# Softmax denominators in the attention phase: reciprocal and broadcast kept on chip with VectorE block transposes and SBUF-to-SBUF copies

A Trainium2 kernel in raw Bass for eight cores, reviewed for correctness before it was run.

## The reference

~~~python
import numpy as np
import jax
import jax.numpy as jnp
def _softmax(x, axis=-1):
    return jax.nn.softmax(x, axis=axis)
def _gelu(x):
    return jax.nn.gelu(x, approximate=True)
def _silu(x):
    return jax.nn.silu(x)
def _sigmoid(x):
    return jax.nn.sigmoid(x)
def _layernorm(x, axis=-1, eps=1e-5):
    m = jnp.mean(x, axis=axis, keepdims=True)
    v = jnp.var(x, axis=axis, keepdims=True)
    return (x - m) / jnp.sqrt(v + eps)
def _scatter_add(tgt, idx, src, axis=0):
    return tgt.at[idx].add(src)
def _segment_sum(src, seg, n):
    return jax.ops.segment_sum(src, seg, n)
kernel_name = 'mk_macaron_d1_jaxref_1024_b04e4e'
def setup_inputs(seed: int = 0):
    np.random.seed(seed)
    _w = jnp.asarray
    def _L0_attn_setup():
        import jax, jax.numpy as jnp
        import numpy as np
        B, S, D = (2, 2048, 1024)
        H = 16
        K = 21
        HD = D // H
        def _tisa_bias(amplitudes, sharpness, offsets, seq_len):
            rel = jnp.arange(-(seq_len - 1), seq_len, dtype=jnp.float32)
            d = rel[None, None, :] - offsets[:, :, None]
            scores = amplitudes[:, :, None] * jnp.exp(-jnp.abs(sharpness)[:, :, None] * d * d)
            scores = scores.sum(axis=1)
            idx = jnp.arange(seq_len)
            rel_idx = idx[None, :] - idx[:, None] + (seq_len - 1)
            return scores[:, rel_idx]
        key = jax.random.key(seed)
        ks = jax.random.split(key, 7)
        x = jax.random.normal(ks[0], (B, S, D), dtype=jnp.float32)
        w_in = jax.random.normal(ks[1], (D, 3 * D), dtype=jnp.float32) * (1.0 / np.sqrt(D))
        w_gate = jax.random.normal(ks[2], (D, 2 * D), dtype=jnp.float32) * (1.0 / np.sqrt(D))
        b_gate = jnp.zeros((2 * D,), dtype=jnp.float32)
        amplitudes = jax.random.normal(ks[3], (H, K), dtype=jnp.float32) * 0.1
        sharpness = jax.random.uniform(ks[4], (H, K), dtype=jnp.float32, minval=0.05, maxval=0.3)
        max_fv, min_fv = (S // 2, 5)
        offsets = jax.random.uniform(ks[5], (H, K), dtype=jnp.float32, minval=-float(max_fv), maxval=float(max_fv))
        return {'x': x, 'w_in': w_in, 'w_gate': w_gate, 'b_gate': b_gate, 'amplitudes': amplitudes, 'sharpness': sharpness, 'offsets': offsets}
    _L0_attn_in = _L0_attn_setup()
    def _L0_ffn_setup():
        import jax, jax.numpy as jnp
        import numpy as np
        HIDDEN = 1024
        N_ROUTED = 16
        N_SHARED = 2
        TOP_K = 2
        MID_R = HIDDEN // 4
        MID_S = HIDDEN // 2
        key = jax.random.key(seed)
        ks = jax.random.split(key, 8)
        s = 0.02
        return {'x': jax.random.normal(ks[0], (2, 1024, HIDDEN), dtype=jnp.float32), 'router_w': jax.random.normal(ks[1], (HIDDEN, N_ROUTED), dtype=jnp.float32) * s, 'wg_r': jax.random.normal(ks[2], (N_ROUTED, HIDDEN, MID_R), dtype=jnp.float32) * s, 'wu_r': jax.random.normal(ks[3], (N_ROUTED, HIDDEN, MID_R), dtype=jnp.float32) * s, 'wd_r': jax.random.normal(ks[4], (N_ROUTED, MID_R, HIDDEN), dtype=jnp.float32) * s, 'wg_s': jax.random.normal(ks[5], (N_SHARED, HIDDEN, MID_S), dtype=jnp.float32) * s, 'wu_s': jax.random.normal(ks[6], (N_SHARED, HIDDEN, MID_S), dtype=jnp.float32) * s, 'wd_s': jax.random.normal(ks[7], (N_SHARED, MID_S, HIDDEN), dtype=jnp.float32) * s}
    _L0_ffn_in = _L0_ffn_setup()
    _d = {
        "L0_attn_x": _L0_attn_in["x"],
        "L0_attn_w_in": _L0_attn_in["w_in"],
        "L0_attn_w_gate": _L0_attn_in["w_gate"],
        "L0_attn_b_gate": _L0_attn_in["b_gate"],
        "L0_attn_amplitudes": _L0_attn_in["amplitudes"],
        "L0_attn_sharpness": _L0_attn_in["sharpness"],
        "L0_attn_offsets": _L0_attn_in["offsets"],
        "L0_ffn_router_w": _L0_ffn_in["router_w"],
        "L0_ffn_wg_r": _L0_ffn_in["wg_r"],
        "L0_ffn_wu_r": _L0_ffn_in["wu_r"],
        "L0_ffn_wd_r": _L0_ffn_in["wd_r"],
        "L0_ffn_wg_s": _L0_ffn_in["wg_s"],
        "L0_ffn_wu_s": _L0_ffn_in["wu_s"],
        "L0_ffn_wd_s": _L0_ffn_in["wd_s"],
    }
    _x0 = _d["L0_attn_x"]
    _d["L0_attn_x"] = jax.random.normal(jax.random.fold_in(jax.random.key(seed), 1), (8, 2048, 1024), dtype=_x0.dtype)
    del _x0
    return _d
def reference(L0_attn_x, L0_attn_w_in, L0_attn_w_gate, L0_attn_b_gate, L0_attn_amplitudes, L0_attn_sharpness, L0_attn_offsets, L0_ffn_router_w, L0_ffn_wg_r, L0_ffn_wu_r, L0_ffn_wd_r, L0_ffn_wg_s, L0_ffn_wu_s, L0_ffn_wd_s):
    def _L0_attn_ref(x, w_in, w_gate, b_gate, amplitudes, sharpness, offsets):
        import jax, jax.numpy as jnp
        import numpy as np
        B, S, D = (2, 2048, 1024)
        H = 16
        K = 21
        HD = D // H
        def _tisa_bias(amplitudes, sharpness, offsets, seq_len):
            rel = jnp.arange(-(seq_len - 1), seq_len, dtype=jnp.float32)
            d = rel[None, None, :] - offsets[:, :, None]
            scores = amplitudes[:, :, None] * jnp.exp(-jnp.abs(sharpness)[:, :, None] * d * d)
            scores = scores.sum(axis=1)
            idx = jnp.arange(seq_len)
            rel_idx = idx[None, :] - idx[:, None] + (seq_len - 1)
            return scores[:, rel_idx]
        b, s, d = x.shape
        proj = x @ w_in
        k, v, q = jnp.split(proj, 3, axis=-1)
        def heads(t):
            return t.reshape(b, s, H, HD).transpose(0, 2, 1, 3)
        q, k, v = (heads(q), heads(k), heads(v))
        scale = 1.0 / jnp.sqrt(jnp.float32(HD))
        scores = jnp.einsum('bhqd,bhkd->bhqk', q, k) * scale
        scores = scores + _tisa_bias(amplitudes, sharpness, offsets, s)[None]
        weights = jax.nn.softmax(scores, axis=-1)
        attn = jnp.einsum('bhqk,bhkd->bhqd', weights, v)
        out = attn.transpose(0, 2, 1, 3).reshape(b, s, d)
        gated = out @ w_gate + b_gate
        a, g = jnp.split(gated, 2, axis=-1)
        return a * jax.nn.sigmoid(g)
    def _L0_ffn_ref(x, router_w, wg_r, wu_r, wd_r, wg_s, wu_s, wd_s):
        import jax, jax.numpy as jnp
        import numpy as np
        HIDDEN = 1024
        N_ROUTED = 16
        N_SHARED = 2
        TOP_K = 2
        MID_R = HIDDEN // 4
        MID_S = HIDDEN // 2
        orig_shape = x.shape
        flat = x.reshape(-1, orig_shape[-1])
        gs = jnp.einsum('td,ndm->tnm', flat, wg_s)
        us = jnp.einsum('td,ndm->tnm', flat, wu_s)
        out = jnp.einsum('tnm,nmd->td', jax.nn.silu(gs) * us, wd_s)
        logits = (flat @ router_w).astype(jnp.float32)
        probs = jax.nn.softmax(logits, axis=-1)
        weights, indices = jax.lax.top_k(probs, TOP_K)
        weights = weights / (weights.sum(axis=-1, keepdims=True) + 1e-09)
        weights = weights.astype(x.dtype)
        comb = jnp.sum(jax.nn.one_hot(indices, N_ROUTED, dtype=x.dtype) * weights[..., None], axis=1)
        g = jnp.einsum('td,edm->tem', flat, wg_r)
        u = jnp.einsum('td,edm->tem', flat, wu_r)
        h = jax.nn.silu(g) * u
        h = h * comb[:, :, None]
        out = out + jnp.einsum('tem,emd->td', h, wd_r)
        return out.reshape(orig_shape)
    x = L0_attn_x
    x = x + 0.5 * _L0_ffn_ref(_layernorm(x, axis=-1), L0_ffn_router_w, L0_ffn_wg_r, L0_ffn_wu_r, L0_ffn_wd_r, L0_ffn_wg_s, L0_ffn_wu_s, L0_ffn_wd_s)
    x = x + _L0_attn_ref(_layernorm(x, axis=-1), L0_attn_w_in, L0_attn_w_gate, L0_attn_b_gate, L0_attn_amplitudes, L0_attn_sharpness, L0_attn_offsets)
    x = x + 0.5 * _L0_ffn_ref(_layernorm(x, axis=-1), L0_ffn_router_w, L0_ffn_wg_r, L0_ffn_wu_r, L0_ffn_wd_r, L0_ffn_wg_s, L0_ffn_wu_s, L0_ffn_wd_s)
    return x
~~~

## The kernel before

This version passed the check below.

Parts that the change does not touch are left out, as marked.

~~~python
from contextlib import ExitStack
import numpy as np
import ml_dtypes
import concourse.bass as bass
import concourse.mybir as mybir
from concourse.bass_utils import run_bass_kernel_spmd
F32 = mybir.dt.float32
BF16 = mybir.dt.bfloat16
F16 = mybir.dt.float16
AF = mybir.ActivationFunctionType
ALU = mybir.AluOpType
AXX = mybir.AxisListType.X
S, DM, H, HD = 2048, 1024, 16, 64
NT, NDCH = S // 128, DM // 128
NE, NSH, MIDR, MIDS = 16, 2, 256, 512
TB, NTB = 512, S // 512
NU = NE + 2 * NSH
TAB = 2 * S - 1
NGRP = 8
NBLK = 47
NRING = 3
NXR = 5
EW = 4096
RP = 2048
WRC = 2 * NDCH * MIDR + 2 * DM
WSC = 2 * NDCH * MIDS + 4 * DM
CF_I128, CF_I47 = 0, 128
CF_REV = CF_I47 + NBLK
CF_K128 = CF_REV + 16
CF_L = CF_K128 + 15
CF_K3 = CF_L + 256
CF_TILE = CF_K3 + 5
CF_P = CF_TILE + 32
CFN = CF_P + 1
ENGS = ("tensor", "vector", "scalar", "sync", "gpsimd")
class Ph:
# ... lines 37 to 45 left out
    def op(self, eng, fn, inc=None, amt=1):
# ... lines 47 to 51 left out
        return ev
    def dma(self, eng, out, in_, inc, slow=False):
        return self.op(eng, lambda h, o=out, i=in_, s=slow: h.dma_start(
            out=o, in_=i, allow_slow_non_contiguous=s), inc=inc, amt=16)
    def drain(self, eng):
        self.items[eng].append(("o", lambda h: h.drain(), None, 1))
    def emit(self):
        with self.nc.Block() as block:
            for eng in ENGS:
# ... lines 61 to 63 left out
                def run(h, items=items):
                    waited = {}
                    pending = {}
                    def flush():
                        for sname in sorted(pending):
                            v = pending[sname]
                            if waited.get(sname, -1) < v:
                                h.wait_ge(self.sems[sname], v)
                                waited[sname] = v
# ... lines 73 to 86 left out
def load_value(h, name, ap, low, high):
    reg = h.alloc_register(name)
    h.reg_load(reg, ap)
    return reg, h.snap(reg, donate=True, min_val=low, max_val=high)
def free_registers(h, regs, first_id, end_id):
    for i in range(first_id, end_id):
# ... lines 93 to 101 left out
def build_nc():
    nc = bass.Bass("TRN2", target_bir_lowering=False)
    x_in = nc.dram_tensor("x", [S, DM], F32, kind="ExternalInput")
    w_in = nc.dram_tensor("w_in", [DM, 3 * DM], F32, kind="ExternalInput")
    w_gate = nc.dram_tensor("w_gate", [DM, 2 * DM], F32, kind="ExternalInput")
    b_gate = nc.dram_tensor("b_gate", [2 * DM], F32, kind="ExternalInput")
    prm_in = nc.dram_tensor("prm", [128, 9], F32, kind="ExternalInput")
    router_in = nc.dram_tensor("router_w", [DM, NE], F32, kind="ExternalInput")
    wr_pk = nc.dram_tensor("wr_pk", [NE, 128, WRC], F32, kind="ExternalInput")
    ws_pk = nc.dram_tensor("ws_pk", [NSH, 128, WSC], F32, kind="ExternalInput")
    cf_d = nc.dram_tensor("cf", [128, CFN], F32, kind="ExternalInput")
    cb_d = nc.dram_tensor("cb", [128, 256], BF16, kind="ExternalInput")
    identb_d = nc.dram_tensor("identb", [128, 128], BF16, kind="ExternalInput")
    idf32_d = nc.dram_tensor("idf32", [128, 128], F32, kind="ExternalInput")
    onesf_d = nc.dram_tensor("onesf", [128, 128], F32, kind="ExternalInput")
    ind2_d = nc.dram_tensor("ind2", [128, 2], BF16, kind="ExternalInput")
    reduc_d = nc.dram_tensor("reduc", [128, H], F32, kind="ExternalInput")
    relbc_d = nc.dram_tensor("relbc", [128, TAB], F32, kind="ExternalInput")
    out_d = nc.dram_tensor("out", [S, DM], F32, kind="ExternalOutput")
    etab_d = nc.dram_tensor("etab_scr", [H, TAB], F16)
    rbc_d = nc.dram_tensor("rbc_scr", [2, 1024], F32)
    sel_d = nc.dram_tensor("sel", [128, 2], F32, kind="ExternalInput")
    wrb_d = nc.dram_tensor("wrb_scr", [NE, 128, WRC], BF16)
    wsb_d = nc.dram_tensor("wsb_scr", [NSH, 128, WSC], BF16)
    h_d = nc.dram_tensor("h_scr", [S, DM], BF16)
    y_d = nc.dram_tensor("y_scr", [NBLK * 128, DM], F32)
    names = ["t", "v", "s", "g", "dx", "dk", "dga", "dpr", "dre", "did", "det", "dqm", "dkm", "dwg", "dcv"]
    names += [f"de{i}" for i in range(8)]
    names += [f"dwi{i}" for i in range(3)]
    names += [f"{k}{i}" for k in ("dra", "drb") for i in range(2)]
    names += [f"{k}{i}" for k in ("dsg", "dsd") for i in range(2)]
    names += [f"dh{i}" for i in range(7)]
    names += [f"{k}{i}" for k in ("drl", "dxx", "do") for i in range(4)]
    names += [f"dp{i}_{j}" for i in range(NRING) for j in range(2)]
    names += [f"dw{i}_{j}_{k}" for i in range(3) for j in range(2)
              for k in range(3)]
    names += [f"dxr{i}" for i in range(NXR)]
    names += [f"dy{i}" for i in range(2)]
    names += [f"dc{i}" for i in range(8)]
    cnt = {k: 0 for k in names}
    with ExitStack() as octx:
        sems = {n: octx.enter_context(nc.semaphore(n)) for n in cnt}
        def SB(ctx, name, shape, dt):
            return ctx.enter_context(nc.sbuf_tensor(name, shape, dt))
        def PS(ctx, name, shape, dt):
            return ctx.enter_context(nc.psum_tensor(name, shape, dt))
        xt = SB(octx, "xt", [128, NT * DM], F32)
        hf = SB(octx, "hf", [128, NDCH * S], BF16)
        identb = SB(octx, "identb_s", [128, 128], BF16)
        idf32 = SB(octx, "idf32_s", [128, 128], F32)
        onesf = SB(octx, "onesf_s", [128, 128], F32)
        sel = SB(octx, "sel_s", [128, 2], F32)
        ind2 = SB(octx, "ind2_s", [128, 2], BF16)
        rw_im = SB(octx, "rw_im", [128, NDCH * NE], BF16)
        def tev():
            return ("t", cnt["t"])
        def vev():
            return ("v", cnt["v"])
        def sev():
            return ("s", cnt["s"])
        def blanket(ph):
            for e in ENGS:
                for k in ("dk", "dga", "det"):
                    if cnt[k]:
                        ph.wait(e, (k, cnt[k]))
        def ffn_phase(tag):
            with ExitStack() as ctx:
# ... lines 169 to 171 left out
                AX = [(1, 128)]
                def sb(name, cols, dt):
                    return SB(ctx, f"f{tag}_{name}", [128, cols], dt)
                ring = [sb(f"ring{k}", NRING * RP, BF16) for k in range(3)]
                wsg = sb("wsg", 2 * NDCH * MIDS, BF16)
# ... lines 177 to 233 left out
                def A(fn, *evs):
                    for e in evs:
                        ph.wait("scalar", e)
                    return ph.op("scalar", fn, inc="s")
                def T(fn, last=True):
                    return ph.op("tensor", fn, inc="t" if last else None)
                x_in_ev = [None] * 4
                ev_tab_out = None
                st_done = {}
                def group_stats(q4):
                    for t in range(q4 * 4, q4 * 4 + 4):
                        for hh in range(2):
                            ev = V(lambda h, t=t, hh=hh: h.bn_stats(
                                out=stats[:, t * 12 + hh * 6: t * 12 + hh * 6 + 6],
                                in_=xt[:, t * DM + hh * 512: t * DM + hh * 512 + 512]),
                                x_in_ev[q4])
                    return ev
                ev_tab_mm = None
                if first:
                    prm = sb("prm", 9, F32)
                    cpr = sb("cpr", 9, F32)
                    reduc = lg[:, 0:H]
                    ev_prm = ph.dma("sync", prm[:, :], prm_in[:, :], "dpr")
                    ev_red = ph.dma("sync", reduc, reduc_d[:, :], "dre")
                    ev_idb = ph.dma("sync", identb[:, :], identb_d[:, :], "did")
                    slot = [ring[i // 3][:, :].bitcast(F32)[
                        :, (i % 3) * 1024: (i % 3) * 1024 + 1024] for i in range(8)]
                    ev_rel = [None] * 4
                    def load_rel(i):
                        n = min(1024, TAB - 1024 * i)
                        ev_rel[i] = ph.dma("sync", slot[i][:, 0:n],
                                           relbc_d[:, 1024 * i: 1024 * i + n], f"drl{i}")
                    def load_x(i):
                        x_in_ev[i] = ph.dma(
                            "sync",
                            _ap(xt, i * 4 * DM, [(NT * DM, 128), (DM, 4), (1, DM)]),
                            _ap(x_in, i * 512 * DM, [(DM, 128), (128 * DM, 4), (1, DM)]),
                            f"dxx{i}")
                    load_rel(0)
                    load_rel(1)
                    load_x(0)
                    load_rel(2)
                    load_rel(3)
                    for i in range(1, 4):
                        load_x(i)
                    for dst, src in ((idf32, idf32_d), (onesf, onesf_d),
                                     (ind2, ind2_d), (sel, sel_d)):
                        ph.dma("sync", dst[:, :], src[:, :], "dk")
                    ph.wait("tensor", ev_red)
                    ph.wait("tensor", ev_idb)
                    ev_rw = ph.dma(
                        "gpsimd",
                        _ap(rw_im, 0, [(NDCH * NE, 128), (NE, NDCH), (1, NE)]),
                        _ap(router_in, 0, [(NE, 128), (128 * NE, NDCH), (1, NE)]),
                        "dga")
                    ph.wait("tensor", ev_rw)
                    V(lambda h: h.tensor_scalar(
                        out=cpr[:, 6:9], in0=prm[:, 6:9], scalar1=-1.0,
                        scalar2=None, op0=ALU.mult), ev_prm)
                    ev = A(lambda h: h.activation(
                        out=cpr[:, 0:3], in_=prm[:, 3:6], func=AF.Abs), ev_prm)
                    ev_cp = V(lambda h: h.tensor_scalar(
                        out=cpr[:, 3:6], in0=cpr[:, 0:3], scalar1=-1.0,
                        scalar2=None, op0=ALU.mult), ev)
                    etab16 = pbuf[:, :].bitcast(mybir.dt.float16)
                    ev_q = [None, None]
                    ev_ac = [None, None]
# ... lines 301 to 347 left out
                    for args in t_exp:
                        table_exp(*args)
                    ph.waits("sync", ev_pe)
                    ev_tab_out = ph.dma("sync", etab_d[:, :], etab16[0:16, 0:TAB], "det")
                ev_cf = [ph.dma("sync", cf[:, :], cf_d[:, :], "dx"),
# ... lines 353 to 379 left out
                def logits(t):
# ... lines 381 to 388 left out
                    return ev
                def group_scale(q4):
                    ev = st_done[q4] if q4 in st_done else group_stats(q4)
                    for t in range(q4 * 4, q4 * 4 + 4):
# ... lines 393 to 411 left out
                for q4 in range(4):
# ... lines 413 to 416 left out
                    for t in ts:
# ... lines 418 to 421 left out
                        ev_ap = A(lambda h, t=t, sl=sl: h.activation(
                            out=hst[sl], in_=xt[:, t * DM: t * DM + DM],
                            func=AF.Identity, bias=negmr[:, t: t + 1],
                            scale=rstd[:, t: t + 1]), ev_nm, ev_rs)
                        ph.wait("sync", ev_ap)
                        hd_ev.append(ph.dma("sync", h_d[t * 128: t * 128 + 128, :],
                                            hst[sl], f"dh{sl}"))
# ... lines 429 to 561 left out
                TE = [(16, 16), (1, 16)]
# ... lines 563 to 691 left out
                BE = [(16, NBLK), (1, 16)]
# ... lines 693 to 790 left out
                def gather(b):
                    ph.wait("gpsimd", ev_idx)
                    ph.wait("gpsimd", tr_ev.get(b - NXR))
                    xg_ev[b] = ph.op("gpsimd", lambda h: h.indirect_dma_start(
                        out=xr[b % NXR][:, :], out_offset=None, in_=h_d[:, :],
# ... lines 796 to 798 left out
                def transp(b):
                    ph.wait("tensor", xg_ev[b])
                    ph.wait("tensor", xT_ev.get(b - 1, ev_hf))
                    for c in range(NDCH):
                        ev = T(lambda h, c=c: h.transpose(
# ... lines 804 to 839 left out
                def block_g(b):
                    ph.wait("tensor", xT_ev[b])
                    if b < NRING:
                        ph.wait("tensor", ev_pre[b])
                    ph.waits("tensor", st_ev.get(b - 2, []))
                    ph.wait("tensor", hc_ev.get(b - 1, ev_pgfree[0]))
                    for c in range(NDCH):
                        ev = T(lambda h, c=c: h.matmul(
# ... lines 848 to 870 left out
                def block_d(b):
                    k = b % 2
                    ph.wait("tensor", hc_ev[b])
                    ph.wait("tensor", yc_ev.get(b - 1, ev_sl))
                    for hv in range(2):
                        for m in range(2):
# ... lines 877 to 884 left out
                    yc_ev[b] = A(lambda h: h.copy(out=yst[k][:, :], in_=pY[:, :]),
                                 ev, yd_ev.get(b - 2))
                    ph.wait("sync", yc_ev[b])
                    yd_ev[b] = ph.dma("sync", y_d[b * 128: b * 128 + 128, :],
                                      yst[k][:, :], f"dy{k}")
# ... lines 890 to 933 left out
                def cgather(j):
                    t, k = j // 2, j % 2
                    ph.wait("gpsimd", cd_ev.get(j - 8))
                    cg_ev[j] = ph.op("gpsimd", lambda h: h.indirect_dma_start(
                        out=yg[j % 8], out_offset=None, in_=y_d[:, :],
# ... lines 939 to 961 left out
                if not first:
                    for t in range(NT):
                        ph.wait("sync", x_ev[t])
                        if t % 4 == 3:
                            ev = ph.dma(
# ... lines 967 to 969 left out
                                _ap(xt, (t - 3) * DM,
                                    [(NT * DM, 128), (DM, 4), (1, DM)]), f"do{t // 4}")
                            out_ev.append(ev)
                    ph.waits("sync", out_ev)
                    ph.op("sync", lambda h: h.nop())
                ph.emit()
        def attn_phase():
            with ExitStack() as ctx:
                ph = Ph(nc, sems, cnt)
                blanket(ph)
                KQ = 7 * 1024
                def sb(name, cols, dt):
                    return SB(ctx, f"at_{name}", [128, cols], dt)
                af = sb("af", NDCH * S, BF16)
                kq = sb("kq", 2 * KQ, BF16)
                vt = sb("vt", 2 * S, BF16)
                ebuf = sb("e", 2 * EW, F16)
                wpart = [sb(f"w{k}", NDCH * 128, BF16) for k in range(3)]
                pexp = sb("pexp", 2 * 1024, BF16)
                pt = sb("pt", 4 * 1024, BF16)
                num_sb = sb("num", 512, F32)
                den_sb = sb("den", 512, F32)
                sq = sb("sq", 2 * 512, BF16)
                negmh = sb("ngm", 16, F32)
                m4 = sb("m4", 4, F32)
                v4 = sb("v4", 1, F32)
                d4 = sb("d4", 4, F32)
                b4 = sb("b4", 4, F32)
                nw = sb("nw", 8, F32)
                rr = sb("rr", 8, F32)
                on32 = sb("on", 32, BF16)
                stats = sb("st", NT * 12, F32)
                mv = sb("mv", NT * 2, F32)
                vtmp = sb("vt_", NT, F32)
                rstd = sb("rs", NT, F32)
                negmr = sb("nm", NT, F32)
                htb = [pt[:, i * DM: i * DM + DM] for i in range(4)]
                p_s = PS(ctx, "at_ps", [128, 2 * 1024], F32)
                p_n = PS(ctx, "at_pn", [128, 512], F32)
                p_d = PS(ctx, "at_pd", [128, 512], F32)
                p_f = PS(ctx, "at_pf", [128, 2 * 512], F32)
                def V(fn, *evs):
                    ph.waits("vector", evs)
                    return ph.op("vector", fn, inc="v")
                def A(fn, *evs):
                    ph.waits("scalar", evs)
                    return ph.op("scalar", fn, inc="s")
                def G(fn, *evs):
                    ph.waits("gpsimd", evs)
                    return ph.op("gpsimd", fn, inc="g")
                def T(fn, last=True):
                    return ph.op("tensor", fn, inc="t" if last else None)
                def D(eng, out, in_, inc, *evs):
                    ph.waits(eng, evs)
                    return ph.dma(eng, out, in_, inc)
                HWC = WRC // 2
                pieces = [(wsb_d, ws_pk, n, i) for n in range(NSH)
# ... lines 1027 to 1029 left out
                def convert_piece():
                    if pieces:
                        dst, src, n, i = pieces.pop(0)
                        ph.dma("gpsimd", dst[n, :, i * HWC: (i + 1) * HWC],
                               src[n, :, i * HWC: (i + 1) * HWC], "dcv")
                w_ev = {}
# ... lines 1036 to 1044 left out
                for part in range(3):
                    load_w(0, part)
                ev_on = V(lambda h: h.memset(on32[:, :], 1.0))
                e_ev = {}
                def load_e(g, j, ev):
                    n = min(512, 3968 - 512 * j)
                    e_ev[(g, j)] = D(
                        "sync", _ap(ebuf, 512 * j, [(2 * EW, 128), (EW, 2), (1, n)]),
                        _ap(etab_d, 2 * g * TAB + 512 * j,
                            [(1, 128), (TAB, 2), (1, n)]), f"de{j}", ev)
# ... lines 1055 to 1060 left out
                hf_ev = {}
                for q4 in range(4):
                    ts = range(q4 * 4, q4 * 4 + 4)
                    for t in ts:
                        for hh in range(2):
                            ev = V(lambda h, t=t, hh=hh: h.bn_stats(
                                out=stats[:, t * 12 + hh * 6: t * 12 + hh * 6 + 6],
                                in_=xt[:, t * DM + hh * 512: t * DM + hh * 512 + 512]))
                    for t in ts:
                        ev_mv = V(lambda h, t=t: h.bn_aggr(
                            out=mv[:, t * 2: t * 2 + 2],
                            in_=stats[:, t * 12: t * 12 + 12]), ev)
                    c4 = slice(q4 * 4, q4 * 4 + 4)
                    ev = V(lambda h, q4=q4, c4=c4: h.tensor_scalar(
                        out=vtmp[:, c4],
                        in0=_ap(mv, q4 * 8 + 1, [(NT * 2, 128), (2, 4)]),
                        scalar1=1e-5, scalar2=None, op0=ALU.add), ev_mv)
                    ev = V(lambda h, c4=c4: h.reciprocal(
                        out=vtmp[:, c4], in_=vtmp[:, c4]), ev)
                    ev_rs = A(lambda h, c4=c4: h.activation(
                        out=rstd[:, c4], in_=vtmp[:, c4], func=AF.Sqrt), ev)
                    ev_nm = V(lambda h, q4=q4, c4=c4: h.scalar_tensor_tensor(
                        out=negmr[:, c4],
                        in0=_ap(mv, q4 * 8, [(NT * 2, 128), (2, 4)]),
                        scalar=-1.0, in1=rstd[:, c4],
                        op0=ALU.mult, op1=ALU.mult), ev_rs)
                    for t in ts:
                        ev_ap = A(lambda h, t=t: h.activation(
                            out=htb[t % 4], in_=xt[:, t * DM: t * DM + DM],
                            func=AF.Identity, bias=negmr[:, t: t + 1],
                            scale=rstd[:, t: t + 1]), ev_nm, ev_rs, tr_ev.get(t - 4))
                        ph.wait("tensor", ev_ap)
                        ph.wait("tensor", ln_free[t % 4])
                        pl = p_s[:, (t % 4) * 512: (t % 4) * 512 + 512].bitcast(BF16)
                        for c in range(NDCH):
                            ev = T(lambda h, c=c, t=t, pl=pl: h.transpose(
                                pl[:, c * 128: c * 128 + 128],
                                htb[t % 4][:, c * 128: c * 128 + 128],
                                identb[:, :]), last=c == NDCH - 1)
                        tr_ev[t] = ev
                        hf_ev[t] = ln_free[t % 4] = V(lambda h, t=t, pl=pl: h.tensor_copy(
                            out=_ap(hf, t * 128,
                                    [(NDCH * S, 128), (S, NDCH), (1, 128)]),
                            in_=pl[:, :]), ev)
                f_free = [None, None]
                f_last = [1]
                f_open = [None]
                small = []
                def f_bank():
                    b = 1 - (f_open[0] if f_open[0] is not None else f_last[0])
                    f_last[0] = b
# ... lines 1112 to 1121 left out
                def project(g, part, tch):
                    st = {}
                    def piece(i):
                        if i == 0:
                            st["b"] = f_bank()
                            f_open[0] = st["b"]
                            ph.wait("tensor", f_free[st["b"]])
                            ph.wait("tensor", w_ev[(g, part)])
                            for t in range(4):
# ... lines 1131 to 1153 left out
                    def evac():
# ... lines 1155 to 1176 left out
                        if tch == 3 and part < 2:
                            nm = "q" if part == 0 else "k"
                            for i in range(4):
                                ph.wait("sync", kq_ev[(g, nm, i)])
                            ph.wait("sync", sc_last.get(g - 2))
                            for bnd in range(2):
                                lo, so = bnd * 64, 64 - bnd * 64
# ... lines 1184 to 1199 left out
                def norms(g):
# ... lines 1201 to 1208 left out
                    def piece(i):
                        if i == 0:
                            st["b"] = f_bank()
                            f_open[0] = st["b"]
                            ph.wait("tensor", f_free[st["b"]])
                            st["s"] = [square(0), square(1)]
                        b = st["b"]
# ... lines 1216 to 1235 left out
                    def piece2():
                        st["b2"] = b = f_bank()
                        ph.wait("tensor", f_free[b])
                        ph.wait("tensor", st["m4"])
                        st["t2"] = T(lambda h: h.transpose(
# ... lines 1241 to 1249 left out
                    def piece3():
                        st["b3"] = b = f_bank()
                        ph.wait("tensor", f_free[b])
                        ph.wait("tensor", st["d4"])
                        st["t3"] = T(lambda h: h.matmul(
# ... lines 1255 to 1306 left out
                NS = NGRP * 64
# ... lines 1308 to 1317 left out
                def scores(s):
                    g, qg, c2, hd = step_of(s)
                    o = kqv(g)
                    base, mb = hd * 64, 64 - hd * 64
                    ph.wait("tensor", exp_ev.get(s - 2))
                    if s % 64 == 0:
                        for i in range(4):
# ... lines 1325 to 1348 left out
                def multiply(s):
# ... lines 1350 to 1353 left out
                    mul_ev[s] = V(lambda h: h.tensor_tensor(
                        out=_ap(pt, (s % 4) * 1024, [(4096, 128), (512, 2), (1, 512)]),
                        in0=_ap(pexp, (s % 2) * 1024, [(2048, 128), (512, 2), (1, 512)]),
                        in1=_ap(ebuf, hd * EW + w0, [(2 * EW, 128), (128, 2), (1, 512)]),
                        op=ALU.mult), exp_ev[s], blk_ev.get(s // 2 - 2))
                    if hd == 1 and g + 1 < NGRP and (qg, c2) in e_last:
                        load_e(g + 1, e_last[(qg, c2)], mul_ev[s])
                        if (qg, c2) == (3, 7):
                            load_e(g + 1, 7, mul_ev[s])
                def pv_num(k):
                    g, qg, c2, _ = step_of(2 * k)
                    ph.wait("tensor", mul_ev[2 * k])
                    ph.wait("tensor", mul_ev[2 * k + 1])
                    if c2 == 0:
                        ph.wait("tensor", copy_ev[0])
                        ph.wait("tensor", v_ev[g])
                    for j in range(2):
                        for hd in range(2):
                            vo = (g % 2) * S + (2 * c2 + j) * 128 + hd * 64
                            po = ((2 * k + hd) % 4) * 1024 + j * 512
                            ev = T(lambda h, hd=hd, vo=vo, po=po, j=j: h.matmul(
                                p_n[hd * 64: hd * 64 + 64, :], vt[:, vo: vo + 64],
                                pt[:, po: po + 512],
                                start=(c2 == 0 and j == 0), stop=(c2 == 7 and j == 1)),
                                last=(j == 1 and hd == 1))
                    return ev
                def pv_den(k):
                    g, qg, c2, _ = step_of(2 * k)
                    if c2 == 0:
                        ph.wait("tensor", copy_ev[1])
                        if k == 0:
                            ph.wait("tensor", ev_on)
                    for j in range(2):
                        for hd in range(2):
                            po = ((2 * k + hd) % 4) * 1024 + j * 512
                            r = 32 * (2 * j + hd)
                            ev = T(lambda h, po=po, r=r: h.matmul(
                                p_d[r: r + 32, :], on32[:, :], pt[:, po: po + 512],
                                start=(c2 == 0), stop=(c2 == 7)),
                                last=(j == 1 and hd == 1))
                    blk_ev[k] = ev
                    pv_last[g] = ev
                def finish(k, s):
                    g, qg, _, _ = step_of(2 * k)
                    st = {}
                    par = (g * 4 + qg) % 2
                    prev = later.pop("af", None)
                    copy_ev[0] = V(lambda h: h.tensor_copy(
                        out=num_sb[:, :], in_=p_n[:, :]), blk_ev[k], prev)
                    copy_ev[1] = V(lambda h: h.tensor_copy(
                        out=den_sb[:, :], in_=p_d[:, :]), blk_ev[k], prev)
                    ev_num, ev_den = copy_ev
                    def den_mm():
                        st["b"] = b = f_bank()
                        ph.wait("tensor", f_free[b])
                        ph.wait("tensor", ev_den)
                        for j in range(4):
                            ev = T(lambda h, j=j: h.matmul(
                                _ap(p_f, b * 512 + j, [(1024, 128), (4, 2)]),
                                _ap(den_sb, j, [(512, 128), (4, 128)]),
                                sel[:, :], start=True, stop=True), last=j == 3)
                        st["t"] = ev
                    def recip():
                        b = st["b"]
                        f_free[b] = ev = V(lambda h: h.reciprocal(
                            out=rr[:, :], in_=p_f[:, b * 512: b * 512 + 8]),
                            st["t"], later.get("rr"))
                        st["d1"] = D(
                            "sync", _ap(rbc_d, par * 1024, [(4, 128), (512, 2), (1, 4)]),
                            _ap(rr, 0, [(8, 128), (4, 2), (1, 4)]), f"dra{par}", ev)
                        later["rr"] = st["d1"]
                    def bcast():
                        ph.wait("sync", st["d1"])
                        ph.wait("sync", st["t"])
                        for hd in range(2):
                            st["d2"] = ph.dma(
                                "sync", den_sb[hd * 64: hd * 64 + 64, :],
                                _ap(rbc_d, par * 1024 + hd * 512, [(0, 64), (1, 512)]),
                                f"drb{par}")
                    def scale():
                        ev = V(lambda h: h.tensor_tensor(
                            out=_ap(af, g * S + 2047 - qg * 512,
                                    [(NDCH * S, 128), (-1, 512)]),
                            in0=num_sb[:, :], in1=den_sb[:, :], op=ALU.mult),
                            ev_num, st["d2"])
                        af_ev[(g, qg)] = ev
                        later["af"] = ev
                    later[s + 2] = [("pe", den_mm), ("dve", recip), ("sp", bcast)]
                    later[s + 15] = [("dve", scale)]
                s = 0
                while s < NS + 6 + 15:
                    if s < NS and s % 64 == 0:
                        g = s // 64
                        fill = []
                        evacs = []
                        if g + 1 < NGRP:
                            for parts, evac in pair_units(g + 1):
                                for i, f in enumerate(parts):
                                    fill.append((f, evac if i == len(parts) - 1 else None))
                    if s < NS and s % 8 == 0:
                        convert_piece()
                    if s < NS:
                        scores(s)
                    k = (s - 4) // 2
                    done = None
                    if s >= 4 and k < NS // 2:
                        first = k % 8 == 0
                        if s % 2 == 0 and not first:
                            pv_num(k)
                        if s % 2 == 1:
# ... lines 1464 to 1466 left out
                            if k % 8 == 7:
                                done = k
                    todo = later.pop(s, [])
                    for kind, f in todo:
                        if kind == "pe":
                            f()
                    evac = None
# ... lines 1474 to 1505 left out
                g_free = [exp_ev[NS - 2], exp_ev[NS - 1], f_free[0]]
                ph.wait("tensor", f_free[1])
                for e in wg_ev:
                    ph.wait("tensor", e)
# ... lines 1510 to 1514 left out
                for t in reversed(range(NT)):
                    for hv in range(2):
# ... lines 1517 to 1541 left out
                        sg_ev[p2] = A(lambda h, s2=s2, g2=g2: h.activation(
                            out=s2, in_=g2, func=AF.Sigmoid), ev_g, am_ev.get(it - 2),
                            mul_ev[NS - 1])
                        ev_a = V(lambda h, pb=pb, hv=hv, a2=a2: h.tensor_tensor(
                            out=a2, in0=pb[:, 0:512],
                            in1=bias[:, hv * 512: hv * 512 + 512], op=ALU.add), ev,
                            am_ev.get(it - 2))
                        g_free[it % 3] = ev_a
                        am_ev[it] = V(lambda h, a2=a2, s2=s2: h.tensor_tensor(
# ... lines 1551 to 1554 left out
                            in1=a2, op=ALU.add), am_ev[it])
                        it += 1
                ph.emit()
        out_ev = []
        ffn_phase(0)
        attn_phase()
        ffn_phase(1)
    return nc
_CACHE = {}
def _consts():
    if "c" not in _CACHE:
        rel = (np.arange(TAB, dtype=np.float32) - (S - 1))
        ind2 = np.zeros((128, 2), dtype=ml_dtypes.bfloat16)
        ind2[0:64, 0] = 1
        ind2[64:128, 1] = 1
        sel = np.zeros((128, 2), dtype=np.float32)
        sel[[0, 64], 0] = 1.0
        sel[[32, 96], 1] = 1.0
        reduc = np.zeros((128, H), dtype=np.float32)
        for p in range(128):
            reduc[p, p // 8] = 1.0
        cf = np.zeros((128, CFN), dtype=np.float32)
        cf[:, CF_I128:CF_I128 + 128] = np.arange(128)
        cf[:, CF_I47:CF_I47 + NBLK] = np.arange(NBLK)
        cf[:, CF_REV:CF_REV + 16] = 16 - np.arange(16)
        cf[:, CF_K128:CF_K128 + 15] = 128 * np.arange(1, 16)
        cf[:, CF_L:CF_L + 256] = np.tril(np.ones((16, 16))).reshape(-1)
        cf[:, CF_K3:CF_K3 + 5] = NRING * np.arange(1, 6)
        cf[:, CF_TILE:CF_TILE + 32] = np.tile(np.arange(16), 2)
        cf[:, CF_P] = np.arange(128)
        cb = np.ones((128, 256), dtype=ml_dtypes.bfloat16)
        cb[:, 0:128] = np.triu(np.ones((128, 128)), 1)
        _CACHE["c"] = {
            "cf": cf,
            "cb": cb,
            "identb": np.eye(128, dtype=ml_dtypes.bfloat16),
            "idf32": np.eye(128, dtype=np.float32),
            "onesf": np.ones((128, 128), dtype=np.float32),
            "ind2": ind2,
            "sel": sel,
            "reduc": reduc,
            "relbc": np.broadcast_to(rel, (128, TAB)).copy(),
        }
    return _CACHE["c"]
def _rows(w, n):
    w = np.asarray(w, np.float32)
    e, r, c = w.shape
    return w.reshape(e, n, 128, c).transpose(0, 2, 1, 3).reshape(e, 128, n * c)
def _pack_bias(*parts):
    prm = np.zeros((H, 8, 3, 3), dtype=np.float32)
    for k, p in enumerate(parts):
        pad = np.zeros((H, 24), dtype=np.float32)
        pad[:, 0:21] = np.asarray(p, np.float32)
        prm[:, :, k, :] = pad.reshape(H, 3, 8).transpose(0, 2, 1)
    return prm.reshape(128, 9)
def _pack_routed(g, u, d):
    gu = np.concatenate([np.asarray(g, np.float32), np.asarray(u, np.float32)], axis=2)
    return np.ascontiguousarray(np.concatenate(
        [_rows(gu, NDCH), _rows(d, 2)], axis=2))
# ... lines 1614 to 1616 left out
def kernel(L0_attn_x, L0_attn_w_in, L0_attn_w_gate, L0_attn_b_gate,
# ... lines 1618 to 1623 left out
    c = _consts()
    x = np.ascontiguousarray(np.asarray(L0_attn_x, dtype=np.float32))
    shared = {
        "w_in": np.ascontiguousarray(np.asarray(L0_attn_w_in, np.float32)),
# ... lines 1628 to 1643 left out
~~~

## The change

The change removes the fp32 selector matmul and the DRAM round trip that turned softmax denominators into broadcast reciprocals. Denominators now accumulate into four 32-row quadrants of `p_d`, one per head and query half, over 256 columns. A VectorE 32×32 block transpose puts the queries on partitions, a reciprocal on eight columns follows, and a widened copy with a second transpose restores the row layout. Eight SBUF-to-SBUF DMAs then spread the rows into `den_sb`, and the LayerNorm scratch is folded into the two new buffers to save SBUF.

~~~diff
--- before.py
+++ after.py
@@ -118,18 +118,16 @@
     reduc_d = nc.dram_tensor("reduc", [128, H], F32, kind="ExternalInput")
     relbc_d = nc.dram_tensor("relbc", [128, TAB], F32, kind="ExternalInput")
     out_d = nc.dram_tensor("out", [S, DM], F32, kind="ExternalOutput")
     etab_d = nc.dram_tensor("etab_scr", [H, TAB], F16)
-    rbc_d = nc.dram_tensor("rbc_scr", [2, 1024], F32)
-    sel_d = nc.dram_tensor("sel", [128, 2], F32, kind="ExternalInput")
     wrb_d = nc.dram_tensor("wrb_scr", [NE, 128, WRC], BF16)
     wsb_d = nc.dram_tensor("wsb_scr", [NSH, 128, WSC], BF16)
     h_d = nc.dram_tensor("h_scr", [S, DM], BF16)
     y_d = nc.dram_tensor("y_scr", [NBLK * 128, DM], F32)
     names = ["t", "v", "s", "g", "dx", "dk", "dga", "dpr", "dre", "did", "det", "dqm", "dkm", "dwg", "dcv"]
     names += [f"de{i}" for i in range(8)]
     names += [f"dwi{i}" for i in range(3)]
-    names += [f"{k}{i}" for k in ("dra", "drb") for i in range(2)]
+    names += ["drb"]
     names += [f"{k}{i}" for k in ("dsg", "dsd") for i in range(2)]
     names += [f"dh{i}" for i in range(7)]
     names += [f"{k}{i}" for k in ("drl", "dxx", "do") for i in range(4)]
     names += [f"dp{i}_{j}" for i in range(NRING) for j in range(2)]
@@ -149,9 +147,8 @@
         hf = SB(octx, "hf", [128, NDCH * S], BF16)
         identb = SB(octx, "identb_s", [128, 128], BF16)
         idf32 = SB(octx, "idf32_s", [128, 128], F32)
         onesf = SB(octx, "onesf_s", [128, 128], F32)
-        sel = SB(octx, "sel_s", [128, 2], F32)
         ind2 = SB(octx, "ind2_s", [128, 2], BF16)
         rw_im = SB(octx, "rw_im", [128, NDCH * NE], BF16)
         def tev():
             return ("t", cnt["t"])
@@ -276,9 +273,9 @@
                     load_rel(3)
                     for i in range(1, 4):
                         load_x(i)
                     for dst, src in ((idf32, idf32_d), (onesf, onesf_d),
-                                     (ind2, ind2_d), (sel, sel_d)):
+                                     (ind2, ind2_d)):
                         ph.dma("sync", dst[:, :], src[:, :], "dk")
                     ph.wait("tensor", ev_red)
                     ph.wait("tensor", ev_idb)
                     ev_rw = ph.dma(
@@ -997,13 +994,14 @@
                 b4 = sb("b4", 4, F32)
                 nw = sb("nw", 8, F32)
                 rr = sb("rr", 8, F32)
                 on32 = sb("on", 32, BF16)
-                stats = sb("st", NT * 12, F32)
-                mv = sb("mv", NT * 2, F32)
-                vtmp = sb("vt_", NT, F32)
-                rstd = sb("rs", NT, F32)
-                negmr = sb("nm", NT, F32)
+                den_t = sb("dt", 256, F32)
+                den_r = sb("dr", 256, F32)
+                stats, mv = den_r, den_t
+                vtmp = den_t[:, 32:48]
+                rstd = den_t[:, 48:64]
+                negmr = den_t[:, 64:80]
                 htb = [pt[:, i * DM: i * DM + DM] for i in range(4)]
                 p_s = PS(ctx, "at_ps", [128, 2 * 1024], F32)
                 p_n = PS(ctx, "at_pn", [128, 512], F32)
                 p_d = PS(ctx, "at_pd", [128, 512], F32)
@@ -1072,17 +1070,17 @@
                             in_=stats[:, t * 12: t * 12 + 12]), ev)
                     c4 = slice(q4 * 4, q4 * 4 + 4)
                     ev = V(lambda h, q4=q4, c4=c4: h.tensor_scalar(
                         out=vtmp[:, c4],
-                        in0=_ap(mv, q4 * 8 + 1, [(NT * 2, 128), (2, 4)]),
+                        in0=_ap(mv, q4 * 8 + 1, [(256, 128), (2, 4)]),
                         scalar1=1e-5, scalar2=None, op0=ALU.add), ev_mv)
                     ev = V(lambda h, c4=c4: h.reciprocal(
                         out=vtmp[:, c4], in_=vtmp[:, c4]), ev)
                     ev_rs = A(lambda h, c4=c4: h.activation(
                         out=rstd[:, c4], in_=vtmp[:, c4], func=AF.Sqrt), ev)
                     ev_nm = V(lambda h, q4=q4, c4=c4: h.scalar_tensor_tensor(
                         out=negmr[:, c4],
-                        in0=_ap(mv, q4 * 8, [(NT * 2, 128), (2, 4)]),
+                        in0=_ap(mv, q4 * 8, [(256, 128), (2, 4)]),
                         scalar=-1.0, in1=rstd[:, c4],
                         op0=ALU.mult, op1=ALU.mult), ev_rs)
                     for t in ts:
                         ev_ap = A(lambda h, t=t: h.activation(
@@ -1383,64 +1381,56 @@
                         ph.wait("tensor", copy_ev[1])
                         if k == 0:
                             ph.wait("tensor", ev_on)
                     for j in range(2):
-                        for hd in range(2):
-                            po = ((2 * k + hd) % 4) * 1024 + j * 512
-                            r = 32 * (2 * j + hd)
-                            ev = T(lambda h, po=po, r=r: h.matmul(
-                                p_d[r: r + 32, :], on32[:, :], pt[:, po: po + 512],
-                                start=(c2 == 0), stop=(c2 == 7)),
-                                last=(j == 1 and hd == 1))
+                        for r in range(4):
+                            po = ((2 * k + r // 2) % 4) * 1024 + j * 512 + r % 2 * 256
+                            ev = T(lambda h, po=po, r=r, j=j: h.matmul(
+                                p_d[32 * r: 32 * r + 32, 0:256], on32[:, :],
+                                pt[:, po: po + 256], start=(c2 == 0 and j == 0),
+                                stop=(c2 == 7 and j == 1)), last=(j == 1 and r == 3))
                     blk_ev[k] = ev
                     pv_last[g] = ev
                 def finish(k, s):
                     g, qg, _, _ = step_of(2 * k)
                     st = {}
-                    par = (g * 4 + qg) % 2
                     prev = later.pop("af", None)
-                    copy_ev[0] = V(lambda h: h.tensor_copy(
+                    rows = later.pop("rows", [])
+                    copy_ev[0] = ev_num = V(lambda h: h.tensor_copy(
                         out=num_sb[:, :], in_=p_n[:, :]), blk_ev[k], prev)
-                    copy_ev[1] = V(lambda h: h.tensor_copy(
-                        out=den_sb[:, :], in_=p_d[:, :]), blk_ev[k], prev)
-                    ev_num, ev_den = copy_ev
-                    def den_mm():
-                        st["b"] = b = f_bank()
-                        ph.wait("tensor", f_free[b])
-                        ph.wait("tensor", ev_den)
-                        for j in range(4):
-                            ev = T(lambda h, j=j: h.matmul(
-                                _ap(p_f, b * 512 + j, [(1024, 128), (4, 2)]),
-                                _ap(den_sb, j, [(512, 128), (4, 128)]),
-                                sel[:, :], start=True, stop=True), last=j == 3)
-                        st["t"] = ev
+                    copy_ev[1] = V(lambda h: h.transpose(
+                        den_t[:, :], p_d[:, 0:256]), blk_ev[k], *rows)
                     def recip():
-                        b = st["b"]
-                        f_free[b] = ev = V(lambda h: h.reciprocal(
-                            out=rr[:, :], in_=p_f[:, b * 512: b * 512 + 8]),
-                            st["t"], later.get("rr"))
-                        st["d1"] = D(
-                            "sync", _ap(rbc_d, par * 1024, [(4, 128), (512, 2), (1, 4)]),
-                            _ap(rr, 0, [(8, 128), (4, 2), (1, 4)]), f"dra{par}", ev)
-                        later["rr"] = st["d1"]
-                    def bcast():
-                        ph.wait("sync", st["d1"])
-                        ph.wait("sync", st["t"])
-                        for hd in range(2):
-                            st["d2"] = ph.dma(
-                                "sync", den_sb[hd * 64: hd * 64 + 64, :],
-                                _ap(rbc_d, par * 1024 + hd * 512, [(0, 64), (1, 512)]),
-                                f"drb{par}")
+                        ev = V(lambda h: h.reciprocal(
+                            out=rr[:, :], in_=_ap(den_t, 0, [(256, 128), (32, 8)])),
+                            copy_ev[1])
+                        st["r"] = V(lambda h: h.tensor_copy(
+                            out=_ap(den_r, 0, [(256, 128), (32, 8), (1, 32)]),
+                            in_=_ap(rr, 0, [(8, 128), (1, 8), (0, 32)])), ev)
+                    def turn():
+                        ev = V(lambda h: h.transpose(den_t[:, :], den_r[:, :]), st["r"])
+                        ph.wait("sync", ev)
+                        ph.wait("sync", prev)
+                        later["rows"] = []
+                        for r in range(4):
+                            hd, qh = r // 2, r % 2
+                            for lo in (hd * 64, hd * 64 + 32):
+                                st["d"] = ph.dma(
+                                    "sync",
+                                    den_sb[lo: lo + 32, qh * 256: qh * 256 + 256],
+                                    den_t[32 * r: 32 * r + 32, :], "drb")
+                        later["rows"] = [st["d"]]
                     def scale():
                         ev = V(lambda h: h.tensor_tensor(
                             out=_ap(af, g * S + 2047 - qg * 512,
                                     [(NDCH * S, 128), (-1, 512)]),
                             in0=num_sb[:, :], in1=den_sb[:, :], op=ALU.mult),
-                            ev_num, st["d2"])
+                            ev_num, st["d"])
                         af_ev[(g, qg)] = ev
                         later["af"] = ev
-                    later[s + 2] = [("pe", den_mm), ("dve", recip), ("sp", bcast)]
-                    later[s + 15] = [("dve", scale)]
+                    later[s + 1] = [("dve", recip)]
+                    later[s + 2] = [("dve", turn)]
+                    later[s + 14] = [("dve", scale)]
                 s = 0
                 while s < NS + 6 + 15:
                     if s < NS and s % 64 == 0:
                         g = s // 64
@@ -1566,11 +1556,8 @@
         rel = (np.arange(TAB, dtype=np.float32) - (S - 1))
         ind2 = np.zeros((128, 2), dtype=ml_dtypes.bfloat16)
         ind2[0:64, 0] = 1
         ind2[64:128, 1] = 1
-        sel = np.zeros((128, 2), dtype=np.float32)
-        sel[[0, 64], 0] = 1.0
-        sel[[32, 96], 1] = 1.0
         reduc = np.zeros((128, H), dtype=np.float32)
         for p in range(128):
             reduc[p, p // 8] = 1.0
         cf = np.zeros((128, CFN), dtype=np.float32)
@@ -1590,9 +1577,8 @@
             "identb": np.eye(128, dtype=ml_dtypes.bfloat16),
             "idf32": np.eye(128, dtype=np.float32),
             "onesf": np.ones((128, 128), dtype=np.float32),
             "ind2": ind2,
-            "sel": sel,
             "reduc": reduc,
             "relbc": np.broadcast_to(rel, (128, TAB)).copy(),
         }
     return _CACHE["c"]
~~~

## The check

The check is the build for the chip, then a run in the instruction-level simulator with its race detector on. The run must end, and the outputs must be finite and agree with the reference within bounds. The ways it can end:

A. it passes
B. a data race: two accesses to the same memory (SBUF, PSUM or DRAM) that nothing orders, a PSUM bank conflict among them
C. a semaphore race: a wait that different increments can meet, or an increment or clear that is not ordered with a wait and can change what the wait sees
D. deadlock or hang: instructions wait on each other for ever, whether the build finds the cycle, the simulator stops, or the run times out
E. NaN or inf turns up in an output or on the way
F. wrong values: finite, but they differ from the reference by more than the check allows
G. a read of memory that was never written or still holds another tile's data, or an access out of bounds
H. the build refuses the kernel: no space, an operand or instruction that the hardware rules do not allow, or a check of the builder such as low-precision accumulation
I. the chip stops the program with an error

## The review, before the run

**PSUM `p_d`.** `po = ((2 * k + r // 2) % 4) * 1024 + j * 512 + r % 2 * 256` picks head `r//2`, key tile `j` and query half `r%2`, which matches the `pt` layout written by `multiply`. Each r owns a quadrant, and `start=(c2 == 0 and j == 0)` clears only that quadrant's written-bits (the Trainium skill, "PSUM — Partial Sum Buffer"). The four interleaved groups therefore do not disturb each other, and j=1 accumulates. The reader waits `blk_ev[k]`. The next group's first write waits `copy_ev[1]`, which is now the transpose. Columns 256–511 are neither written nor read.

**Layout.** VectorE transposes each 32×32 block in place (the Trainium skill, "VectorE: DVE Perf Modes").
- After the first transpose, `den_t[32r+i, 32b+*]` = den_r(32b+i).
- `rr[32r+i, b]` is its reciprocal, read at stride 32.
- The zero-step copy fills `den_r[p, 32b+c] = rr[p, b]`.
- The second transpose gives `den_t[32r+i, 32b+c]` = 1/den_r(32b+c), so every row of quadrant r holds all 256 reciprocals.
- The eight DMAs cover rows {0, 32, 64, 96}+32 and both column halves, so all 128×512 of `den_sb` is written. Head and half match `num_sb`.

**Ordering of `den_t`, `den_r`, `rr`.** Within a round, recip waits `copy_ev[1]`, the copy waits recip, and the turn waits `st["r"]`. Across rounds, the new transpose waits `*rows`, the last drb count. Those DMAs waited for the turn, so every earlier VectorE access is ordered transitively.

**`den_sb`.** The DMAs wait `prev`, the previous scale. Scale waits `st["d"]`. Sync waits `ev` and then the older `prev` on the same semaphore "v". Existing code, such as `pv_num` with `mul_ev`, `copy_ev` and `v_ev`, already relies on pending waits keeping the maximum.

**Semaphore `drb`.** Each round adds 8×16 = 128, and only the full count is waited on. The next round's DMAs start after a VectorE op that follows scale's wait, so no later increment can meet an earlier wait. The total is 32×128 = 4096, the largest count among the DMA semaphores; nothing shown limits it.

**Schedule.** `finish` runs at s = 16m+3. Recip is at +1, turn at +2, scale at +14 (16m+17), and the next finish is at 16m+19. "af" and "rows" are set before they are popped. The last finish is s=515 and its scale is s=529, below the loop end of 533. Every wait names an already emitted operation, so no cycle can form. The old loop already ran "dve" items at both parities.

**Aliased LayerNorm scratch.** `stats` needs 192 of 256 columns. `mv`, `vtmp`, `rstd` and `negmr` take columns 0–31, 32–47, 48–63 and 64–79, which are disjoint. Both `_ap(mv, …)` row steps were changed to 256. ScalarE's last reads feed `ev_ap`, which TensorE waits on long before `blk_ev[7]`, so the first transpose is ordered after them.

**`p_f`.** Removing `den_mm` leaves `f_free` with its remaining users. `f_bank` still avoids the open bank, and its users still wait on `f_free`.

**Removed names.** The visible uses of `sel`, `rbc_d`, `dra` and `later["rr"]` are all gone.

**SBUF space: the place of least trust.** Per partition, rounding small tensors to 32 bytes:
- Persistent tensors: 65536 + 32768 + 256 + 512 + 512 + 32 + 256 = 99872.
- Attention tensors: 110592 large + 320 small + 2048 new = 112960.
- Total: 212832, against 224 KiB − 16 KiB, about 208 KiB usable (the Trainium skill, "SBUF — State Buffer").

It fits with little left. Without the aliasing it would need 1088 more and overflow. A hidden small tensor or coarser padding would make the build refuse. Folding in even the 64-byte tensors suggests the budget was counted.

**Operand rules.** The transposes are fp32, [128,256], both dimensions multiples of 32, one PSUM input, SBUF output. The DMAs touch SBUF only. Reciprocals are of positive fp32 sums.

Chances: A 0.79, B 0.04, C 0.02, D 0.01, E 0.01, F 0.03, G 0.01, H 0.08, I 0.01.

Forecast: A

## The result

The version passed the check. It also gave the right result on a Trainium2 chip.

## Which parts matter

Each of these was run through the same check:

- the change without its part at lines 1084 to 1393 (from `in0=_ap(mv, q4 * 8, [(NT * 2, 128), (2, 4)]),`) of the kernel before: was refused by the build ("DOES NOT COMPILE: [INTERNAL_ERROR] [NCC_INLA001] Unhandled exception with message: === BIR verification failed === / Reason: Argument access pattern illegal partition step. / Instruction: I-15890")

## Why

**Row step of the folded LayerNorm scratch.** `mv` is now `den_t`, whose row is 256 fp32. Both hand-built reads changed from `(NT * 2, 128)`, a step of 32, to `(256, 128)`. The run with one part left out bears on this. That part holds two things: the second `mv` pattern and the `pv_den` rewrite. Without it the build stops with "Argument access pattern illegal partition step."

The message names an instruction number, not a line. The restored `pv_den` uses plain slices and had built before, so the stale 32-element step over a 256-element row is the only candidate in that range. One forgotten literal is enough to lose the build.

**The sum layout in `pv_den`.** The same run also restored the old `pv_den`, but the build stopped first, so that run says nothing about it. By reading, the old quadrants `32 * (2 * j + hd)` keep the two key tiles apart over 512 columns, and `sel` used to add them. The new code lets j accumulate in place (`start=(c2 == 0 and j == 0)`) and gives each quadrant one head and one query half. With the old quadrants, each quadrant of `p_d[:, 0:256]` would hold half the keys and half the queries, giving finite wrong values (not run).

**Block transposes.** `h.transpose(den_t[:, :], p_d[:, 0:256])` turns 32×32 blocks in place. The 32 rows of a quadrant are equal because `on32` has 32 equal columns. Column `32b` therefore holds 32 distinct queries on 32 partitions, `rr` takes those eight columns, and the zero-step copy refills 32 equal columns. The second transpose restores 256 queries along each row. All 256 columns of `den_r` are written before they are read.

**Reuse of `den_t`.** The eight DMAs read it after `turn`. The next group's first transpose waits `*rows`, which holds `st["d"]`, the last `drb` count. By reading, that wait repeats an order that already holds: `scale` runs on VectorE at `s + 14`, two steps before the next `finish`, and has waited for the same count (a run without `rows` was not made).

**Reuse of `den_sb`.** The DMAs wait `prev`, the earlier `scale`. `scale` waits `st["d"]`, that is 8 × 16 = 128 more increments than the round before. All eight share one semaphore, so only the full count proves that all landed. No increment of the next round can come early, because its DMAs follow VectorE work that comes after the wait for that full count.

**Closures.** `recip` reads `copy_ev[1]` when it is called, not when it is defined. It runs at `s + 1`. The next `finish` is 16 steps later, so the event still belongs to its own round.

**Space.** The allocations shown add up to 212832 bytes per partition with 32-byte rounding, against about 208 KiB. The build accepted the kernel. The run does not confirm the rounding. Whether the kernel would fit without the aliasing was not run.

The evidence settles that the whole version passes the check and that the part at lines 1084 to 1393 is needed to build. It does not test the `rows` wait, the `prev` wait or the quadrant order one by one.

## On a chip

The version gave the right result on a Trainium2 chip, so the VectorE transpose out of PSUM and the SBUF-to-SBUF copies work there for the inputs used. A simulator pass alone would leave open whether timing on silicon exposes an unordered access; the changed path answers with semaphore waits between its producers and consumers, and the result line reports one right result, not a sweep of timings.

## The review in hindsight

The forecast was right. The steps that decided it were the element-by-element trace of the two transposes, ending in "every row of quadrant r holds all 256 reciprocals", and the check that VectorE has waited for the DMA count before the new transpose overwrites `den_t`.

The review put its least trust in SBUF space and gave the row steps half a line: "Both `_ap(mv, …)` row steps were changed to 256." It found the right fact but did not say what a missed one would cost. The run with a part left out shows the answer: the build refuses the kernel.

"The largest count among the DMA semaphores" was stated without counting the others. It carried no weight in the forecast.

## What to carry to other kernels

When a small tensor is folded into a larger one, search for every hand-built access pattern on it and recompute the partition step from the new row length; in the run here the build refused a stale partition step. When a run with a part left out fails at build, it says nothing about the other edits in that part, so those still need to be traced by hand. When several DMAs share one semaphore, wait only for the full count of the batch and see that no later increment can meet that wait in the batch's place; here the next batch cannot start before that wait.
